# A change to a kernel

A Trainium2 kernel in raw Bass. Each change is traced through the code before it is run; then its result is given, and at the end why.

## The inputs

The reference program's inputs, by name, type and shape:

~~~text
x: float32 [8, 128, 512]
ctx_4096: float32 [8, 128, 512]
fside_Bx32xSxS2_0: float32 [8, 32, 128, 128]
mask_BxSxS2_bk0: bool [8, 128, 128]
L0_attn_up_w: float32 [128, 512]
L0_attn_gate_w: float32 [128, 512]
L0_attn_local_point: float32 [128]
L0_attn_local_approx_output: float32 [512, 128]
L0_attn_fuse_weight: float32 [512, 128, 6]
L0_attn_discount_factor: float32 [6]
L0_attn_ffn_gate_w: float32 [1248, 512]
L0_attn_ffn_up_w: float32 [1248, 512]
L0_attn_ffn_down_w: float32 [512, 1248]
L0_xattn_Wq: float32 [512, 4096]
L0_xattn_Wk: float32 [512, 4096]
L0_xattn_Wv: float32 [512, 4096]
L0_xattn_Wo: float32 [4096, 512]
L0_ffn_W_org: float32 [512, 512]
L0_ffn_lora_down: float32 [8, 512, 64]
L0_ffn_lora_up: float32 [8, 64, 512]
L0_ffn_lora_keys: float32 [8, 128]
L0_ffn_Wq: float32 [128, 512]
L1_attn_qkv_w: float32 [12288, 512]
L1_attn_out_w: float32 [512, 4096]
L1_attn_gate_w: float32 [4096, 512]
L1_attn_norm_w: float32 [4096]
L1_xattn_Wq: float32 [512, 512]
L1_xattn_Wk: float32 [512, 128]
L1_xattn_Wv: float32 [512, 128]
L1_xattn_Wo: float32 [512, 512]
L1_ffn_weight_q3: int8 [8192, 12]
L1_ffn_weight_norm: float32 [8192, 1]
L1_ffn_bias: float32 [512]
~~~

## The kernel

This version passes the check below. Parts that the changes do not touch are left out, as marked.

~~~python
import numpy as np
import concourse.bass as bass
from concourse import mybir
from contextlib import ExitStack
FP32 = mybir.dt.float32
F32R = mybir.dt.float32r
I32 = mybir.dt.int32
U8 = mybir.dt.uint8
ACT = mybir.ActivationFunctionType
ALU = mybir.AluOpType
AX = mybir.AxisListType
P = 128
B, S, D = 8, 128, 512
T = B * S
KC = D // P
HALF = T // 2
HB = B // 2
NSLOT, PIECE = 5, 1024
TAYLOR = 7
FG = 5
FPAD = FG * 256
HG = 16
E, R = 8, 64
KVH, GQ, HD = 8, 4, 16
EPS = 1e-5
MASKED = 1e30
PJ_PER = dict(ln=B, taylor=4, ffn=FG * 8, l0x=HG * 16, l0f=8, l1a=HG * 20, l1xv=4, l1x=4 * KC, l1f=4)
PJ_ORDER = ["ln0", "taylor", "ffn", "ln1", "l0x", "ln2", "l0f", "ln3", "l1a", "ln4", "l1xv", "l1x", "l1f", "ln5"]
# ... lines 29 to 33 left out
L0X_STEPS = [("T", 0), ("F", 0), ("V", 0), ("T", 1), ("F", 1), ("O", 0), ("V", 1), ("T", 2), ("F", 2), ("O", 1),
             ("V", 2), ("T", 3), ("F", 3), ("O", 2), ("V", 3), ("F", 4), ("S", 0), ("O", 3), ("F", 5), ("F", 6),
             ("F", 7)]
L1A_STEPS = [("F", 0), ("V", 0), ("F", 1), ("O", 0), ("V", 1), ("F", 2), ("O", 1), ("V", 2), ("F", 3), ("O", 2),
             ("V", 3), ("F", 4), ("O", 3), ("F", 5), ("S", 0), ("F", 6), ("F", 7), ("F", 8), ("F", 9)]
def halves(engine, groups, half):
    last = groups - 1
# ... lines 41 to 50 left out
    pair(B // 2 - 1, False, True)
def starts(order, per):
    at, out = 0, {}
    for name in order:
        out[name] = at
# ... lines 56 to 62 stand in the diff
TP = dict(l0x=0, l1x=HG * B)
SLOT = dict(
    taylor=[0] * 5,
    ffn=[1, 1, 1],
    l0x=[1 + FG, 1 + FG, 1 + FG, 1],
    l0f=[1 + FG + HG, 1 + FG + HG, 1 + FG + HG, 1 + HG, 1],
    l0f_up=2 + FG + HG,
    l1a=[3 + FG + HG, 2 + FG + HG, 2 + FG + HG, 2 + HG, 2],
    l1x=[3 + FG + 2 * HG, 2 + FG + 2 * HG, 2 + FG + 2 * HG, 2 + 2 * HG, 2 + HG],
    l1x_o=[3 + FG + 2 * HG, 3 + 2 * HG],
)
def build(nc, a):
    ctx = ExitStack()
    with ctx:
        def sb(name, shape, dt=FP32):
            return ctx.enter_context(nc.sbuf_tensor(name, shape, dt))
        def psum(name):
            return ctx.enter_context(nc.psum_tensor(name, [P, 512], FP32))
        def sem(name):
            return ctx.enter_context(nc.semaphore(name))
        RAW = sb("raw", [P, NSLOT, PIECE])
        WH = sb("w_hi", [P, NSLOT, PIECE], F32R)
        WL = sb("w_lo", [P, NSLOT, PIECE], F32R)
        X = sb("x", [P, B, D])
        XTH = sb("xt_hi", [P, KC, T], F32R)
        XTL = sb("xt_lo", [P, KC, T], F32R)
        with ExitStack() as shared:
            Y = shared.enter_context(nc.sbuf_tensor("y", [P, B, D], FP32))
            SQ = shared.enter_context(nc.sbuf_tensor("sumsq", [P, B, 256], FP32))
            G = shared.enter_context(nc.sbuf_tensor("gate", [P, 2, 512], FP32))
            F = shared.enter_context(nc.sbuf_tensor("silu", [P, 2, 512], FP32))
# ... lines 94 to 99 stand in the diff
            FS = shared.enter_context(nc.sbuf_tensor("side", [P, 2, HB, 2, S], FP32))
        KXH = sb("keys_hi", [P, 2, 512], F32R)
        KXL = sb("keys_lo", [P, 2, 512], F32R)
        with ExitStack() as shared:
            M = shared.enter_context(nc.sbuf_tensor("mask_bias", [P, B, S], FP32))
            MI = shared.enter_context(nc.sbuf_tensor("mask_int", [P, B, S // 4], I32))
            QI = shared.enter_context(nc.sbuf_tensor("q3_int", [P, 4, 64, 3], I32))
        VP = sb("values_padded", [P, 2, PIECE], F32R)
        PR = sb("probs", [P, 2, 512])
# ... lines 109 to 123 left out
        CE = sb("coef_exp", [P, 6])
# ... lines 125 to 147 left out
        pj = [psum("pj0"), psum("pj1")]
        sc = [psum("sc0"), psum("sc1")]
        tp = psum("tp")
        pv = psum("pv")
        ou = [psum("ou0"), psum("ou1")]
        consts_in, x_in, fs_in, mask_in = sem("consts_in"), sem("x_in"), [sem("fs_in0"), sem("fs_in1")], sem("mask_in")
        dt_in, out_done = sem("dt_in"), sem("out_done")
        w_in = [sem(f"w_in{s}") for s in range(NSLOT)]
        ta_used = sem("ta_used")
        w_hi = [sem(f"w_hi{s}") for s in range(NSLOT)]
        w_ready = [sem(f"w_ready{s}") for s in range(NSLOT)]
        dve_gate = sem("dve_gate")
        c_in, c_hi, c_ready = [sem("c_in0"), sem("c_in1")], sem("c_hi"), sem("c_ready")
        passed = sem("passed")
        ln_stat, ln_aggr, ln_var, ln_std, ln_rstd, ln_x = (sem(n) for n in
            ("ln_stat", "ln_aggr", "ln_var", "ln_std", "ln_rstd", "ln_x"))
        pj_full, pj_hi, pj_done = sem("pj_full"), sem("pj_hi"), sem("pj_done")
        ou_full, x_done = sem("ou_full"), sem("x_done")
        sc_full, sc_done = sem("sc_full"), sem("sc_done")
        tp_full, pt_hi, tp_done = sem("tp_full"), sem("pt_hi"), sem("tp_done")
        pv_full, ct_hi, pv_done = sem("pv_full"), sem("ct_hi"), sem("pv_done")
        ce_ready, ta_d, ta_k, ta_t, ta_hi, ta_lo = (sem(n) for n in
            ("ce_ready", "ta_d", "ta_k", "ta_t", "ta_hi", "ta_lo"))
        ff_sg, ff_hi, ff_lo = (sem(n) for n in ("ff_sg", "ff_hi", "ff_lo"))
        m_ready, fm_ready = sem("m_ready"), [sem("fm_ready0"), sem("fm_ready1")]
# ... lines 173 to 181 stand in the diff
            ("kr_full", "kr_hi", "kr_lo", "kx_ready", "lx_max", "lx_nm", "lx_exp", "lx_rc", "lx_on"))
        dq, w_deq, bias_added = sem("dq"), sem("w_deq"), sem("bias_added")
        def f32(ap):
            return ap.bitcast(FP32)
        def wslot(t, s, cols):
# ... lines 187 to 198 stand in the diff
            return t[:, m * 512:(m + 1) * 512]
        def q1(t, c):
            return t[:, c * 256:(c + 1) * 256]
        V1 = 1024
        PT1 = V1 + B * P
# ... lines 204 to 207 left out
        TY = [FSF[:, n * 512:(n + 1) * 512] for n in range(4)]
# ... lines 209 to 212 left out
        SG = PR[:, 0, :]
        def part(t, j):
            return t[:, j // 2, (j % 2) * 256:(j % 2 + 1) * 256]
        def score(j):
            return sc[j // 2][:, (j % 2) * 256:(j % 2 + 1) * 256]
        def turned_probs(j):
            return tp[:, (j % 2) * 256:(j % 2 + 1) * 256]
        def nth(base, i, per, j):
            return i * per + (base + j), (base + j) % 2
# ... lines 222 to 226 left out
        def _(sp):
# ... lines 228 to 238 left out
            for dst, name in zip(CONSTS, CONSTS_IN):
                sp.dma_start(dst, a[name]).then_inc(consts_in, 16)
# ... lines 241 to 264 left out
            with sp.Fori(0, HG) as i:
                for s in range(NSLOT):
                    load(s, i + SLOT["l1a"][s], a["l1a_w"][bass.ds(i, 1), s].rearrange("a p n -> (a p) n"))
                sp.wait_ge(sc_done, i * B + 2 + SC["l1a"])
# ... lines 269 to 271 left out
            sp.wait_ge(la_gflo, HG * B)
# ... lines 273 to 276 left out
            for b in range(B):
                sp.wait_ge(x_done, OU["l1f"] + b + 1)
# ... lines 279 to 281 left out
        def _(pool):
            def hold(*waits):
                for s, v in waits:
                    pool.wait_ge(s, v)
                pool.sem_inc(passed, 1)
            def split(s, k, free=None):
                pool.wait_ge(w_in[s], k * 16 + 16)
                hold(*([free] if free else []))
                pool.tensor_tensor(WH[:, s, :], RAW[:, s, :], ONE[:].broadcast_to((P, PIECE)), ALU.mult).then_inc(w_hi[s], 1)
                pool.wait_ge(w_hi[s], k + 1)
                pool.tensor_tensor(WL[:, s, :], RAW[:, s, :], f32(WH[:, s, :]), ALU.subtract).then_inc(w_ready[s], 1)
            def split_ctx(n):
                for c in range(KC):
                    src = FSF[:, (c % 2) * T:(c % 2 + 1) * T]
                    pool.wait_ge(c_in[c % 2], 16 * (2 * n + c // 2 + 1))
                    pool.tensor_tensor(CH[:, c, :], src, ONE[:].broadcast_to((P, T)), ALU.mult).then_inc(c_hi, 1)
                    pool.wait_ge(c_hi, KC * n + c + 1)
                    pool.tensor_tensor(CL[:, c, :], src, f32(CH[:, c, :]), ALU.subtract).then_inc(c_ready, 1)
# ... lines 300 to 325 left out
            pool.memset(Y[:], 0.0).then_inc(y_zero, 1)
            pool.memset(SQ[:], 0.0).then_inc(y_zero, 1)
# ... lines 328 to 345 left out
            def pair(i, first, last):
                def pad_values(bb):
                    hold((pv_full, i * 16 + (PV["l1x"] + 8 * bb - 8)))
                    for t, pad in zip((AH, AL), PADS[bb % 2]):
                        src = f32(t[:, bass.ds(i * 256 + (V1 + bb * P), P)]).rearrange("p (k w) -> p k w", w=HD)
                        pool.tensor_tensor(pad.rearrange("p (k w) -> p k w", w=P)[:, :, 0:HD], src,
                                           ONE[:].unsqueeze(2).broadcast_to((P, KVH, HD)), ALU.mult).then_inc(pad_ready, 1)
                def block_keys(n, part):
# ... lines 354 to 357 left out
                    pool.tensor_tensor(kx[:, n % 2, :].rearrange("p (j s) -> p j s", j=GQ),
                                       keys.unsqueeze(1).broadcast_to((P, GQ, S)),
                                       BM[:].unsqueeze(2).broadcast_to((P, GQ, S)), ALU.mult).then_inc(kx_ready, 1)
# ... lines 361 to 365 left out
                for m in range(16):
                    hold((lx_rc, i * 16 + (m + 1)))
                    p = PR[:, m % 2, :].rearrange("p (h s) -> p h s", h=GQ)
                    pool.tensor_tensor(p, p, RC[:, m % 2 * GQ:(m % 2 + 1) * GQ].unsqueeze(2).broadcast_to((P, GQ, S)),
                                       ALU.mult).then_inc(lx_pn, 1)
# ... lines 371 to 378 left out
        def _(pe):
            def mm3(out, w, x, first=True, last=True):
                (wh, wl), (xh, xl) = w, x
                pe.matmul(out, wh, xh, start=first, stop=False)
                pe.matmul(out, wh, xl, start=False, stop=False)
                return pe.matmul(out, wl, xh, start=False, stop=last)
            def pj_free(n):
                if not isinstance(n, int) or n >= 2:
                    pe.wait_ge(pj_done, n - 1)
# ... lines 388 to 390 left out
            def layer_norm(l):
                for b in range(B):
# ... lines 393 to 397 left out
                    last.then_inc(pj_full, 1)
            def project(fill, w, x, width=512):
# ... lines 400 to 403 left out
                last.then_inc(pj_full, 1)
            def both(ts, f):
                return tuple(f(t) for t in ts)
            XT, C, W, A = (XTH, XTL), (CH, CL), (WH, WL), (AH, AL)
# ... lines 408 to 461 left out
            def l0x_half(now, before):
                for kind, n in L0X_STEPS:
                    if kind in "FS" and now:
                        i, hf = now
                    elif kind in "TVO" and before:
# ... lines 467 to 470 left out
                    if kind == "F" and n < 4:
                        s, x = ((0, XT), (1, C))[n // 2]
                        if hf == 0 and n % 2 == 0:
                            ready(s, i + SLOT["l0x"][s])
                        project(nth(PJ["l0x"], i, 16, hf * 8 + n), wcols(s, n % 2), wide(x, hf))
                    elif kind == "F":
                        if hf == 0 and n == 4:
                            ready(2, i + SLOT["l0x"][2])
                        project(nth(PJ["l0x"], i, 16, hf * 8 + n), rows(C, hf * HB + n - 4), wcols(2, 0, 256, 256), 256)
                    elif kind == "S":
                        pe.wait_ge(pj_done, i * 16 + (PJ["l0x"] + hf * 8 + 4))
# ... lines 482 to 490 stand in the diff
                        pe.wait_ge(tp_done, t + 2)
                        for h in range(2):
                            last = pe.transpose(turned_probs(n)[:, h * S:(h + 1) * S],
                                                part(PR, n)[:, h * S:(h + 1) * S], IDN[:])
                        last.then_inc(tp_full, 1)
                    elif kind == "V":
                        if n == 0:
                            pe.wait_ge(pj_done, i * 16 + (PJ["l0x"] + hf * 8 + 8))
# ... lines 499 to 507 stand in the diff
                        if hf == 0 and n == 0:
                            ready(3, i + SLOT["l0x"][3])
                        pe.wait_ge(pv_done, t + 2)
                        ou_free(m)
                        for h in range(2):
                            last = mm3(ou[bank][:], both(A, lambda t: tile_b(t)[:, h * S:(h + 1) * S]),
# ... lines 514 to 519 left out
            for b in range(B):
                n, bank = nth(OU["l0f"], 0, 0, b)
                pe.wait_ge(pj_done, PJ["ln2"] + b + 1)
                ou_free(n)
                for c in range(KC):
                    last = mm3(ou[bank][:], rows(XT, b)(c), wrows(0)(c), c == 0, c == KC - 1)
# ... lines 526 to 540 left out
            for hf in range(2):
# ... lines 542 to 547 left out
                for b in range(HB):
                    n, bank = nth(OU["l0f"], 0, 0, B + hf * HB + b)
                    ou_free(n)
                    for e in range(KC):
                        s = 4 if e < 2 else 0
                        last = mm3(ou[bank][:], both(A, lambda t: grp(t, e)[:, b * S:(b + 1) * S]),
# ... lines 554 to 556 left out
            def l1a_half(now, before):
                for kind, n in L1A_STEPS:
                    if kind in "FS" and now:
                        i, hf = now
                    elif kind in "VO" and before:
# ... lines 562 to 565 left out
                    if kind == "F" and n < 6:
                        s = (0, 1, 3)[n // 2]
                        if hf == 0 and n % 2 == 0:
                            ready(s, i + SLOT["l1a"][s])
                        project(nth(PJ["l1a"], i, 20, hf * 10 + n), wcols(s, n % 2), wide(XT, hf))
                    elif kind == "F":
                        if hf == 0 and n == 6:
# ... lines 573 to 595 stand in the diff
                        if hf == 0 and n == 0:
                            ready(4, i + SLOT["l1a"][4])
                        pe.wait_ge(la_gflo, t + 1)
                        ou_free(m)
                        for h in range(2):
                            last = mm3(ou[bank][:], both(A, lambda t: tile_b(t)[:, h * S:(h + 1) * S]),
# ... lines 602 to 604 left out
            pe.wait_ge(la_sqa, HG * B + 2)
# ... lines 606 to 610 left out
            ready(4, SLOT["l1x"][4])
            pe.wait_ge(c_ready, 2 * KC)
            for hf in range(2):
                project(nth(PJ["l1xv"], 0, 0, hf), wcols(4, 0), wide(C, hf))
            for s in (2, 3):
                ready(s, SLOT["l1x"][s])
            pe.wait_ge(sc_done, 2 + SC["l1x"])
            pe.wait_ge(x_done, OU["l1x"])
            for hf in range(2):
                if hf:
                    for f in range(2):
# ... lines 622 to 625 left out
                        last.then_inc(pj_full, 1)
# ... lines 627 to 635 left out
            def pair(i, first, last):
# ... lines 637 to 640 left out
                def scores(m):
                    bb, c, u = m // 8 % 2, m // 2 % 4, m % 2
                    n, bank = nth(SC["l1x"], i, 16, m)
                    if m % 16 in (0, 2, 4, 6):
                        pe.wait_ge(pj_done, i * KC + (PJ["l1x"] + m // 16 * KC + c + 1))
# ... lines 646 to 649 left out
                    mm3(sc[bank][:], both(A, lambda t: q1(t, c)[r, bb * S:(bb + 1) * S]),
                        both((KXH, KXL), lambda t: t[r, (m // 2) % 2, :])).then_inc(sc_full, 1)
                def transposes(m):
                    n, bank = nth(TP["l1x"], i, 16, m)
                    pe.wait_ge(lx_pn, i * 16 + (m + 1))
                    pe.wait_ge(tp_done, n + 2)
# ... lines 656 to 658 left out
                def values(m):
# ... lines 660 to 666 left out
                    pe.wait_ge(tp_done, n + 3)
                    mm3(out[:], tuple(t[:, 112 * k:112 * k + P] for t in PADS[bb % 2]),
                        both(A, lambda t: t[:, PT1 + bank * 512:PT1 + (bank + 1) * 512]),
                        k == 0, k == 7).then_inc(pv_full, 1)
                def output(bb):
                    pe.wait_ge(on_done, i * 2 + (2 + bb))
                    pe.wait_ge(x_done, i * 2 + (OU["l1x"] + bb))
# ... lines 674 to 701 left out
            for c in range(KC):
# ... lines 703 to 706 left out
                last.then_inc(pj_full, 1)
            layer_norm(5)
            for b in range(B):
                n, bank = nth(OU["l1f"], 0, 0, b)
                pe.wait_ge(pj_done, PJ["ln5"] + b + 1)
# ... lines 712 to 716 left out
        def _(act):
            def hi(fill, dst, src, scale=1.0):
                act.wait_ge(pj_full, fill[0] + 1)
                act.activation(dst, src, ACT.Copy, scale=scale).then_inc(pj_hi, 1)
# ... lines 721 to 726 left out
            act.sem_inc(lx_exp, 2)
            act.sem_inc(la_sq, 1)
            act.wait_ge(consts_in, 16 * len(CONSTS))
            act.activation(CE[:], DC[:], ACT.Exp, scale=-1.0).then_inc(ce_ready, 1)
            layer_norm(0)
            for hf in range(2):
                for m in range(TAYLOR):
# ... lines 734 to 736 left out
                    act.activation(grp(AH, m), TY[3 * (m % 2)], ACT.Copy,
                                   scale=CE[:, m - 1:m] if m else 1.0).then_inc(ta_hi, 1)
            def ffn_half(now, before):
                for kind, f in FFN_STEPS:
                    if kind == "F" and now:
# ... lines 742 to 744 left out
                        if f % 2 == 0:
                            act.wait_ge(pj_full, n + 1)
                            act.wait_ge(pj_done, n)
                            act.activation(SG, pj[bank][:], ACT.Sigmoid).then_inc(ff_sg, 1)
                        else:
                            act.wait_ge(pj_done, n + 1)
                            if j == 0:
                                act.wait_ge(ou_full, i * B + (OU["ffn"] + hf * HB - HB))
                            act.activation(grp(AH, 2 * hf + j), HF[j], ACT.Copy).then_inc(ff_hi, 1)
            halves(act, FG, ffn_half)
            layer_norm(1)
            def l0x_half(now, before):
                for kind, n in L0X_STEPS:
                    if kind in "FS" and now:
                        i, hf = now
                    elif kind in "TV" and before:
                        i, hf = before
                        t = i * B + (hf * HB + n)
                    else:
                        continue
                    def exps(j):
                        act.wait_ge(sx_nm, i * B + (hf * HB + j + 9))
                        for h in range(2):
                            p = part(PR, j)[:, h * S:(h + 1) * S]
                            last = act.activation(p, p, ACT.Exp, bias=NM[:, j, h:h + 1], accum_out=SU[:, j, h:h + 1])
                        last.then_inc(sx_exp, 1)
# ... lines 771 to 780 stand in the diff
                        exps(0)
# ... lines 782 to 788 stand in the diff
                        act.activation(tile_b(AH), pv[:, 0:256], ACT.Copy).then_inc(ct_hi, 1)
            halves(act, HG, l0x_half)
            layer_norm(2)
            act.wait_ge(lf_v, 3)
            act.activation(LS[:], sc[1][0:B, 0:E], ACT.Exp, bias=LSM[:, 1:2], scale=P ** -0.5,
                           accum_out=LSM[:, 2:3]).then_inc(lf_a, 1)
            for hf in range(2):
                if hf:
                    act.wait_ge(ou_full, OU["l0f"] + B + HB)
                for e in range(KC):
                    n, bank = nth(PJ["l0f"], 0, 0, hf * 4 + e)
                    act.wait_ge(pj_done, n + 1)
                    act.activation(grp(AH, e), TY[bank], ACT.Copy).then_inc(lf_hi, 1)
# ... lines 802 to 817 stand in the diff
                    elif kind == "V" and before:
                        i, hf = before
                        t = i * B + (hf * HB + n)
                    else:
                        continue
                    if kind == "F":
                        m, bank = nth(PJ["l1a"], i, 20, hf * 10 + n)
                        act.wait_ge(pj_full, m + 1)
                        if n in (4, 5):
                            act.wait_ge(pv_done, i * B + (PV["l1a"] + hf * HB + 1))
# ... lines 828 to 844 stand in the diff
                        act.activation(SQT[bank], pv[:, 0:256], ACT.Square).then_inc(la_sq, 1)
# ... lines 846 to 853 stand in the diff
            layer_norm(4)
            for hf in range(2):
                if hf:
                    for f in range(2):
                        fill = nth(PJ["l1xv"], 0, 0, 2 + f)
                        hi(fill, AH[:, V1 + f * HALF:V1 + (f + 1) * HALF], pj[fill[1]][:])
                act.wait_ge(kr_full, hf + 1)
                for m, bank in enumerate(key_banks[hf]):
                    act.activation(CH[:, m, hf * HALF:(hf + 1) * HALF], bank[:], ACT.Copy).then_inc(kr_hi, 1)
            for s in range(2, 4):
                act.wait_ge(w_in[s], (SLOT["l1x_o"][s - 2] + 1) * 16)
                act.activation(WH[:, s, :], RAW[:, s, :], ACT.Copy).then_inc(w_hi[s], 1)
            def pair(i, first, last):
                def queries(f):
                    fill = nth(PJ["l1x"], i, KC, f)
                    hi(fill, q1(AH, f % KC), pj[fill[1]][:, 0:256])
                def exps(m):
                    n, bank = nth(0, i, 16, m)
                    act.wait_ge(lx_nm, n + 1)
                    for h in range(GQ):
                        at = bank * GQ + h
# ... lines 875 to 878 left out
                def heads(bb):
                    act.wait_ge(pv_full, i * 16 + (PV["l1x"] + 8 * bb + 8))
                    act.wait_ge(ou_full, i * 2 + (OU["l1x"] + bb))
                    act.activation(AH[:, ON1:ON1 + 512], (pv, ou[1])[bb % 2][:], ACT.Copy).then_inc(lx_on, 1)
# ... lines 883 to 886 left out
                for m in range(16):
# ... lines 888 to 895 left out
                    act.wait_ge(pv_full, i * 16 + (PV["l1x"] + m - 1))
                    act.activation(AH[:, PT1 + bank * 512:PT1 + (bank + 1) * 512], tp[:], ACT.Copy).then_inc(pt_hi, 1)
# ... lines 898 to 904 left out
            for c in range(KC):
                fill = nth(PJ["l1f"], 0, 0, c)
# ... lines 907 to 909 left out
        def _(dve):
            def lo(fill, hi_at, dst, src, hi_part, scale=None):
                dve.wait_ge(pj_hi, hi_at + 1)
                if scale is None:
                    dve.tensor_tensor(dst, src, f32(hi_part), ALU.subtract).then_inc(pj_done, 1)
                else:
                    dve.scalar_tensor_tensor(dst, src, scale, f32(hi_part), ALU.mult, ALU.subtract).then_inc(pj_done, 1)
            def add_output(n, bank, dst):
                dve.wait_ge(ou_full, n + 1)
                dve.tensor_tensor(dst, dst, ou[bank][:], ALU.add).then_inc(x_done, 1)
# ... lines 920 to 925 left out
            def layer_norm(l):
                if l == 4:
                    dve.wait_ge(la_y, B)
                elif l:
                    dve.wait_ge(x_done, OU[{1: "l0x", 2: "l0f", 3: "l1a", 5: "l1f"}[l]])
# ... lines 931 to 942 left out
                def turned(b):
                    n, bank = nth(PJ[f"ln{l}"], 0, 0, b)
                    at = (slice(None), slice(None), slice(b * S, (b + 1) * S))
                    lo((n, bank), HI[f"ln{l}"] + b, XTL[at], pj[bank][:].rearrange("p (c s) -> p c s", c=KC), XTH[at])
                for b in range(B):
                    if b >= 2:
                        dve.wait_ge(pj_full, PJ[f"ln{l}"] + b - 1)
                    dve.tensor_scalar(PR[:, b % 2, :], X[:, b, :], MV[:, b, 0:1], RS[:, b:b + 1],
                                      ALU.subtract, ALU.mult).then_inc(ln_x, 1)
# ... lines 952 to 955 left out
            def dequantise():
# ... lines 957 to 966 left out
                dve.wait_ge(w_ready[0], SLOT["l1x"][0] + 1)
                dve.wait_ge(w_ready[1], SLOT["l1x"][1] + 1)
# ... lines 969 to 981 left out
                step(dve.tensor_scalar(wf, wf, 1.0 / 7.0, None, ALU.mult))
                step(dve.tensor_tensor(wg, wg, QN2[:].unsqueeze(2).broadcast_to((P, 64, 32)), ALU.mult))
                dve.tensor_tensor(wg, wg, norm.unsqueeze(2).broadcast_to((P, 64, 32)), ALU.subtract).then_inc(w_deq, 1)
            dve.sem_inc(sc_done, 2)
# ... lines 986 to 992 stand in the diff
            dve.wait_ge(ce_ready, 1)
            layer_norm(0)
            def taylor_outputs(hf):
                for b in range(HB):
# ... lines 997 to 999 left out
            for hf in range(2):
                up, delta, keep = TY[0], TY[1], TY[2]
                n0, bank0 = nth(PJ["taylor"], 0, 0, 2 * hf)
                dve.wait_ge(pj_full, n0 + 1)
                if hf:
                    dve.wait_ge(ta_lo, TAYLOR)
                dve.tensor_copy(up, pj[bank0][:]).then_inc(ta_t, 1)
                dve.wait_ge(pj_full, n0 + 2)
                dve.wait_ge(ta_t, hf * TAYLOR + 1)
                dve.tensor_scalar(delta, pj[1 - bank0][:], LP[:], None, ALU.subtract).then_inc(ta_d, 1)
                dve.wait_ge(ta_d, hf + 1)
                dve.tensor_scalar(keep, delta, -2.5, None, ALU.is_ge).then_inc(pj_done, 1)
                dve.wait_ge(pj_done, n0 + 1)
                dve.scalar_tensor_tensor(keep, delta, 2.5, keep, ALU.is_le, ALU.mult).then_inc(pj_done, 1)
                if hf:
                    taylor_outputs(0)
                for m in range(TAYLOR):
                    if m + 1 < TAYLOR:
                        src, dst = TY[3 * (m % 2)], TY[3 * ((m + 1) % 2)]
# ... lines 1019 to 1021 left out
                        if m + 1 == 5:
                            dve.tensor_tensor(dst, src, delta, ALU.mult).then_inc(ta_k, 1)
                            dve.wait_ge(ta_k, hf + 1)
                            dve.tensor_tensor(dst, dst, keep, ALU.mult).then_inc(ta_t, 1)
                        else:
                            dve.tensor_tensor(dst, src, delta, ALU.mult).then_inc(ta_t, 1)
                    dve.wait_ge(ta_hi, hf * TAYLOR + m + 1)
                    if m:
                        dve.scalar_tensor_tensor(grp(AL, m), TY[3 * (m % 2)], CE[:, m - 1:m], f32(grp(AH, m)),
                                                 ALU.mult, ALU.subtract).then_inc(ta_lo, 1)
                    else:
                        dve.tensor_tensor(grp(AL, m), TY[0], f32(grp(AH, m)), ALU.subtract).then_inc(ta_lo, 1)
                if hf:
                    taylor_outputs(1)
            def ffn_half(now, before):
                def chunk_lo(i, hf, j):
                    dve.wait_ge(ff_hi, i * 4 + (2 * hf + j + 1))
                    g = 2 * hf + j
                    dve.tensor_tensor(grp(AL, g), HF[j], f32(grp(AH, g)), ALU.subtract).then_inc(ff_lo, 1)
                for kind, f in FFN_STEPS:
                    if kind == "F" and now:
# ... lines 1043 to 1045 left out
                        if f % 2 == 0:
                            dve.wait_ge(ff_sg, i * 4 + (2 * hf + j + 1))
                            dve.wait_ge(pj_done, n)
                            dve.tensor_tensor(HF[j], pj[bank][:], SG, ALU.mult).then_inc(pj_done, 1)
                            if j:
                                chunk_lo(i, hf, 0)
                        else:
                            dve.wait_ge(pj_full, n + 1)
                            dve.wait_ge(pj_done, n)
                            dve.tensor_tensor(HF[j], HF[j], pj[bank][:], ALU.mult).then_inc(pj_done, 1)
# ... lines 1056 to 1065 left out
            dve.tensor_scalar(MF, MI[:].bitcast(U8).rearrange("p b s -> p (b s)"), -1.0, MASKED,
                              ALU.add, ALU.mult).then_inc(m_ready, 1)
            layer_norm(1)
            def l0x_half(now, before):
                def biased_max(i, hf, j):
# ... lines 1071 to 1073 left out
                    dve.sem_inc(dve_gate, 1)
# ... lines 1075 to 1079 left out
                    last.then_inc(sc_done, 1)
                    dve.wait_ge(sc_done, t + 3)
                    dve.tensor_scalar(NM[:, j, 0:2], MX[:, j, 0:2], -1.0, MASKED / 10,
                                      ALU.mult, ALU.min).then_inc(sx_nm, 1)
                def normalise(i, hf, j):
# ... lines 1085 to 1090 left out
                    p = part(PR, j).rearrange("p (h s) -> p h s", h=2)
                    dve.tensor_tensor(p, p, RC[:, 0:2].unsqueeze(2).broadcast_to((P, 2, S)), ALU.mult).then_inc(sx_pn, 1)
                for kind, n in L0X_STEPS:
                    if kind in "FS" and now:
                        i, hf = now
                    elif kind in "TVO" and before:
                        i, hf = before
                        t = i * B + (hf * HB + n)
# ... lines 1099 to 1111 stand in the diff
                        biased_max(i, hf, 0)
# ... lines 1113 to 1120 stand in the diff
                        dve.wait_ge(ct_hi, t + 1)
                        dve.tensor_tensor(tile_b(AL), pv[:, 0:256], f32(tile_b(AH)), ALU.subtract).then_inc(pv_done, 1)
                    else:
                        m, bank = nth(OU["l0x"], i, B, hf * HB + n)
                        (add_last if isinstance(i, int) and i == HG - 1 else add_output_b)(m, bank, hf * HB + n)
            halves(dve, HG, l0x_half)
            layer_norm(2)
            dve.wait_ge(pj_done, PJ["ln2"] + B)
            for dst, t in ((XM, XTH), (XM2, XTL)):
                dve.tensor_reduce(dst[:].rearrange("p c b -> p (c b)"),
                                  f32(t[:]).rearrange("p c (b s) -> p (c b) s", b=B), axis=AX.X, op=ALU.add).then_inc(lf_sum, 1)
            dve.wait_ge(lf_sum, 2)
            dve.tensor_tensor(XM3[:], XM[:], XM2[:], ALU.add).then_inc(lf_sum, 1)
            for b in range(B):
# ... lines 1135 to 1137 left out
            dve.tensor_scalar(LQT[:], sc[0][:, 0:B], 1.0 / S, None, ALU.mult).then_inc(lf_v, 1)
# ... lines 1139 to 1141 left out
            dve.tensor_scalar(LSM[:, 1:2], LSM[:, 0:1], -P ** -0.5, None, ALU.mult).then_inc(lf_v, 1)
# ... lines 1143 to 1145 left out
            dve.tensor_scalar(LCO[:], LS[:], LSM[:, 3:4], None, ALU.mult).then_inc(lf_v, 1)
# ... lines 1147 to 1151 left out
            for hf in range(2):
                for e in range(KC):
                    n, bank = nth(PJ["l0f"], 0, 0, hf * 4 + e)
                    dve.wait_ge(pj_full, n + 1)
                    dve.tensor_tensor(TY[bank].rearrange("p (b s) -> p b s", b=HB),
                                      pj[bank][:].rearrange("p (b s) -> p b s", b=HB),
                                      LCR[:, e, hf * HB:(hf + 1) * HB].unsqueeze(2).broadcast_to((P, HB, S)),
                                      ALU.mult).then_inc(pj_done, 1)
                    dve.wait_ge(lf_hi, hf * 4 + e + 1)
                    dve.tensor_tensor(grp(AL, e), TY[bank], f32(grp(AH, e)), ALU.subtract).then_inc(lf_lo, 1)
                for b in range(HB):
                    n, bank = nth(OU["l0f"], 0, 0, B + hf * HB + b)
                    add_last(n, bank, hf * HB + b)
# ... lines 1165 to 1186 stand in the diff
                    elif kind in "VO" and before:
                        i, hf = before
                        t = i * B + (hf * HB + n)
                    else:
                        continue
                    if kind == "F":
                        m, bank = nth(PJ["l1a"], i, 20, hf * 10 + n)
                        dve.wait_ge(la_sg, m + (1 - PJ["l1a"]))
                        if n in (4, 5):
                            g = G[:, n - 4, :]
# ... lines 1197 to 1212 stand in the diff
                    elif kind == "V":
                        bank, b = n % 2, hf * HB + n
                        dve.wait_ge(la_sq, t + 2)
                        dve.tensor_tensor(GT[bank].rearrange("p (h s) -> p h s", h=2),
                                          pv[:, 0:256].rearrange("p (h s) -> p h s", h=2),
                                          G[:, :, n * S:(n + 1) * S], ALU.mult).then_inc(pv_done, 1)
# ... lines 1219 to 1226 stand in the diff
            halves(dve, HG, l1a_half)
            dve.wait_ge(la_ss, 1)
            dve.tensor_scalar(SS[:], tp[:, 0:B], 1.0 / (2 * HG * P), EPS, ALU.mult, ALU.add).then_inc(la_v, 1)
            dve.wait_ge(la_a, 1)
            dve.reciprocal(YR[:], SSD[:]).then_inc(la_v, 1)
            dve.wait_ge(la_v, 2)
            for b in range(B):
                dve.scalar_tensor_tensor(X[:, b, :], Y[:, b, :], YR[:, b:b + 1], X[:, b, :],
                                         ALU.mult, ALU.add).then_inc(la_y, 1)
            layer_norm(4)
            for hf in range(2):
                n, bank = nth(PJ["l1xv"], 0, 0, hf)
                dve.wait_ge(pj_full, n + 1)
                dve.tensor_copy(TY[hf], pj[bank][:]).then_inc(pj_done, 1)
            dequantise()
            for hf in range(2):
                if hf:
                    for f in range(2):
                        fill = nth(PJ["l1xv"], 0, 0, 2 + f)
                        at = slice(V1 + f * HALF, V1 + (f + 1) * HALF)
                        lo(fill, HI["l1xv"] + f, AL[:, at], pj[fill[1]][:], AH[:, at])
                at = slice(hf * HALF, (hf + 1) * HALF)
                for m, bank in enumerate(key_banks[hf]):
                    dve.wait_ge(kr_hi, hf * KC + m + 1)
                    dve.tensor_tensor(CL[:, m, at], bank[:], f32(CH[:, m, at]), ALU.subtract).then_inc(kr_lo, 1)
            for s in range(2, 4):
                dve.wait_ge(w_hi[s], SLOT["l1x_o"][s - 2] + 1)
                dve.tensor_tensor(WL[:, s, :], RAW[:, s, :], f32(WH[:, s, :]), ALU.subtract).then_inc(w_ready[s], 1)
            def pair(i, first, last):
                def queries(f):
                    fill = nth(PJ["l1x"], i, KC, f)
                    lo(fill, i * KC + (HI["l1x"] + f), q1(AL, f % KC), pj[fill[1]][:, 0:256], q1(AH, f % KC))
                def row_max(m):
                    n, bank = nth(SC["l1x"], i, 16, m)
# ... lines 1261 to 1263 left out
                    dve.wait_ge(lx_max, i * 16 + (m + 1))
                    dve.tensor_scalar(NM[:, bank, :], MX[:, bank, :], -HD ** -0.5, None, ALU.mult).then_inc(lx_nm, 1)
                def row_recip(m):
                    dve.wait_ge(lx_exp, i * 16 + (m + 3))
# ... lines 1268 to 1274 stand in the diff
                def heads(bb):
                    dve.wait_ge(lx_on, i * 2 + (bb + 1))
                    at = slice(ON1, ON1 + 512)
                    dve.tensor_tensor(AL[:, at], (pv, ou[1])[bb % 2][:], f32(AH[:, at]), ALU.subtract).then_inc(on_done, 1)
                def add(bb):
                    n = i * 2 + (OU["l1x"] + bb)
# ... lines 1281 to 1311 left out
            for c in range(KC):
                fill = nth(PJ["l1f"], 0, 0, c)
# ... lines 1314 to 1325 left out
def kernel(**inputs):
# ... lines 1327 to 1336 left out
    for dst, src in zip(fp, (g[L0 + "ffn_gate_w"], g[L0 + "ffn_up_w"], g[L0 + "ffn_down_w"].T)):
# ... lines 1338 to 1346 left out
    l0x = np.stack([in_cols(g[X0 + n].T) for n in ("Wq", "Wk", "Wv")] + [out_rows(g[X0 + "Wo"])], 1)
# ... lines 1348 to 1352 left out
    l1a = np.stack([in_cols(qkv[n]) for n in range(3)] + [in_cols(g[L1 + "gate_w"]), out_rows(g[L1 + "out_w"].T)], 1)
# ... lines 1354 to 1358 left out
    l1x = np.concatenate([square(g[X1 + "Wq"]), square(wk), blocks(wv).reshape(1, P, PIECE), square(wo)])
# ... lines 1360 to 1388 left out
~~~

## The check

Each version is built for the chip and then run in the instruction-level simulator with its race detector on. The run must end, and the outputs must be finite and agree with the reference within bounds. A version can fail by a data race, a semaphore race, a deadlock, NaN or inf, wrong values, a read of memory that it has not written, or a refusal by the build. The simulator fills memory that was never written with NaN and refuses most reads of bytes that still belong to an earlier tile.

## Change 1, to the kernel above

~~~diff
--- before.py
+++ after.py
@@ -56,7 +56,7 @@
         at += per["ln" if name[:2] == "ln" else name]
     return out
 PJ = starts(PJ_ORDER, PJ_PER)
-HI = starts(PJ_ORDER, {k: v if k in ("ln", "l0x", "l1x", "l1f") else 2 if k == "l1xv" else 0 for k, v in PJ_PER.items()})
+HI = starts(PJ_ORDER, {k: v if k in ("ln", "l1x", "l1f") else 2 if k == "l1xv" else 0 for k, v in PJ_PER.items()})
 OU = starts(OU_ORDER, OU_PER)
 SC = dict(l0x=0, l1a=HG * B, l1x=2 * HG * B)
 PV = dict(l0x=0, l1a=HG * B, l1x=2 * HG * B)
@@ -94,6 +94,10 @@
         CH = sb("ctx_hi", [P, KC, T], F32R)
         CL = sb("ctx_lo", [P, KC, T], F32R)
         NA = 3840
+        with ExitStack() as shared:
+            QK = shared.enter_context(nc.sbuf_tensor("queries_keys", [P, 4, 512], FP32))
+            VT = shared.enter_context(nc.sbuf_tensor("values", [P, HB, 256], FP32))
+            TA = shared.enter_context(nc.sbuf_tensor("probs_turned", [P, 2, 256], FP32))
         AH = sb("act_hi", [P, NA], F32R)
         AL = sb("act_lo", [P, NA], F32R)
         with ExitStack() as shared:
@@ -173,9 +177,8 @@
         sx_nm, sx_exp, sx_sm, sx_rc, sx_pn = (sem(n) for n in ("sx_nm", "sx_exp", "sx_sm", "sx_rc", "sx_pn"))
         lf_sum, lf_pe, lf_v, lf_a, lf_hi, lf_lo = (sem(n) for n in
             ("lf_sum", "lf_pe", "lf_v", "lf_a", "lf_hi", "lf_lo"))
-        y_zero, la_sg, la_hi, la_lo, la_sdhi, la_sdlo, la_sq, la_sqa, la_gfhi, la_gflo = (
-            sem(n) for n in ("y_zero", "la_sg", "la_hi", "la_lo", "la_sdhi", "la_sdlo", "la_sq",
-                             "la_sqa", "la_gfhi", "la_gflo"))
+        y_zero, la_sg, la_sq, la_sqa, la_gfhi, la_gflo = (
+            sem(n) for n in ("y_zero", "la_sg", "la_sq", "la_sqa", "la_gfhi", "la_gflo"))
         la_ss, la_v, la_a, la_y = sem("la_ss"), sem("la_v"), sem("la_a"), sem("la_y")
         pads_zero, pad_ready, on_done, lx_pn = (sem(n) for n in ("pads_zero", "pad_ready", "on_done", "lx_pn"))
         kr_full, kr_hi, kr_lo, kx_ready, lx_max, lx_nm, lx_exp, lx_rc, lx_on = (sem(n) for n in
@@ -187,12 +190,8 @@
             return t[:, s, :].rearrange("p (c n) -> p c n", n=cols)
         def wpair(t, s, cols):
             return t[:, s:s + 2, :].rearrange("p s (c n) -> p (s c) n", n=cols)
-        def qk(t, which, h):
-            return t[:, (2 * which + h) * 512:(2 * which + h + 1) * 512]
-        def vt(t, j):
-            return t[:, 2048 + j * 256:2048 + (j + 1) * 256]
-        def tile_a(t, n=0):
-            return t[:, 3072 + n * 256:3328 + n * 256]
+        def heads_of(which, h, j):
+            return QK[:, 2 * which + h, j * S:(j + 1) * S]
         def tile_b(t):
             return t[:, 3584:3840]
         def grp(t, m):
@@ -482,9 +481,8 @@
                         pe.wait_ge(sc_done, i * B + (hf * HB + 2))
                         for j in range(HB):
                             for h in range(2):
-                                last = mm3(score(j)[:, h * S:(h + 1) * S],
-                                           both(A, lambda t: qk(t, 0, h)[:, j * S:(j + 1) * S]),
-                                           both(A, lambda t: qk(t, 1, h)[:, j * S:(j + 1) * S]))
+                                last = pe.matmul(score(j)[:, h * S:(h + 1) * S], heads_of(0, h, j), heads_of(1, h, j),
+                                                 start=True, stop=True)
                             last.then_inc(sc_full, 1)
                     elif kind == "T":
                         pe.wait_ge(sx_pn, t + 1)
@@ -499,9 +497,8 @@
                         pe.wait_ge(tp_done, t + 3)
                         pe.wait_ge(pv_done, t + 1)
                         for h in range(2):
-                            last = mm3(pv[:, h * S:(h + 1) * S],
-                                       both(A, lambda t: vt(t, n)[:, h * S:(h + 1) * S]),
-                                       both(A, lambda t: tile_a(t)[:, h * S:(h + 1) * S]))
+                            last = pe.matmul(pv[:, h * S:(h + 1) * S], VT[:, n, h * S:(h + 1) * S],
+                                             TA[:, n % 2, h * S:(h + 1) * S], start=True, stop=True)
                         last.then_inc(pv_full, 1)
                     else:
                         m, bank = nth(OU["l0x"], i, B, hf * HB + n)
@@ -573,23 +570,21 @@
                             ready(2, i + SLOT["l1a"][2])
                         project(nth(PJ["l1a"], i, 20, hf * 10 + n), rows(XT, hf * HB + n - 6), wcols(2, 0, 256, 256), 256)
                     elif kind == "S":
-                        pe.wait_ge(la_lo, i * 16 + (hf * 8 + 6))
+                        pe.wait_ge(pj_done, i * 20 + (PJ["l1a"] + hf * 10 + 4))
                         pe.wait_ge(sc_done, i * B + (SC["l1a"] + hf * HB + 2))
                         for j in range(HB):
                             for h in range(2):
-                                last = mm3(score(j)[:, h * S:(h + 1) * S],
-                                           both(A, lambda t: qk(t, 1, h)[:, j * S:(j + 1) * S]),
-                                           both(A, lambda t: qk(t, 0, h)[:, j * S:(j + 1) * S]))
+                                last = pe.matmul(score(j)[:, h * S:(h + 1) * S], heads_of(1, h, j), heads_of(0, h, j),
+                                                 start=True, stop=True)
                             last.then_inc(sc_full, 1)
                     elif kind == "V":
                         if n == 0:
-                            pe.wait_ge(la_lo, i * 16 + (hf * 8 + 10))
-                        pe.wait_ge(la_sdlo, t + 1)
+                            pe.wait_ge(pj_done, i * 20 + (PJ["l1a"] + hf * 10 + 10))
+                        pe.wait_ge(sc_done, t + (SC["l1a"] + 3))
                         pe.wait_ge(pv_done, t + (PV["l1a"] + 1))
                         for h in range(2):
-                            last = mm3(pv[:, h * S:(h + 1) * S],
-                                       both(A, lambda t: vt(t, n)[:, h * S:(h + 1) * S]),
-                                       both(A, lambda t: tile_a(t, n % 2)[:, h * S:(h + 1) * S]))
+                            last = pe.matmul(pv[:, h * S:(h + 1) * S], VT[:, n, h * S:(h + 1) * S],
+                                             part(PR, n)[:, h * S:(h + 1) * S], start=True, stop=True)
                         last.then_inc(pv_full, 1)
                     else:
                         m, bank = nth(OU["l1a"], i, B, hf * HB + n)
@@ -771,10 +766,11 @@
                     if kind == "F":
                         fill = nth(PJ["l0x"], i, 16, hf * 8 + n)
                         bank = pj[fill[1]]
+                        act.wait_ge(pj_full, fill[0] + 1)
                         if n < 4:
-                            hi(fill, qk(AH, n // 2, n % 2), bank[:], S ** -0.5 if n < 2 else 1.0)
+                            act.activation(QK[:, n, :], bank[:], ACT.Copy, scale=S ** -0.5 if n < 2 else 1.0).then_inc(pj_done, 1)
                         else:
-                            hi(fill, vt(AH, n - 4), bank[:, 0:256])
+                            act.activation(VT[:, n - 4, :], bank[:, 0:256], ACT.Copy).then_inc(pj_done, 1)
                         if n in (6, 7):
                             exps(n - 4)
                     elif kind == "S":
@@ -782,7 +778,7 @@
                         exps(1)
                     elif kind == "T":
                         act.wait_ge(tp_full, t + 1)
-                        act.activation(tile_a(AH), turned_probs(n), ACT.Copy).then_inc(pt_hi, 1)
+                        act.activation(TA[:, n % 2, :], turned_probs(n), ACT.Copy).then_inc(tp_done, 1)
                     else:
                         act.wait_ge(pv_full, t + 1)
                         act.wait_ge(ou_full, t + OU["l0x"])
@@ -802,16 +798,6 @@
             layer_norm(3)
             act.wait_ge(y_zero, 2)
             def l1a_half(now, before):
-                def tile_hi(i, hf, j):
-                    t = i * B + (hf * HB + j)
-                    act.wait_ge(sc_done, t + (SC["l1a"] + 3))
-                    act.wait_ge(pv_full, t + (PV["l1a"] - 1))
-                    act.activation(tile_a(AH, j % 2), part(PR, j), ACT.Copy).then_inc(la_sdhi, 1)
-                def fill_hi(i, hf, f):
-                    x = f if f < 4 else f - 2
-                    act.wait_ge(pj_done, i * 20 + (PJ["l1a"] + hf * 10 + f + 1))
-                    dst = qk(AH, f // 2, f % 2) if f < 4 else vt(AH, f - 6)
-                    act.activation(dst, F[:, x % 2, 0:dst.shape[1]], ACT.Copy).then_inc(la_hi, 1)
                 for kind, n in L1A_STEPS:
                     if kind in "FS" and now:
                         i, hf = now
@@ -828,17 +814,9 @@
                             act.activation(G[:, n - 4, :], pj[bank][:], ACT.Sigmoid).then_inc(la_sg, 1)
                         else:
                             x = n if n < 4 else n - 2
-                            act.wait_ge(la_lo, i * 16 + (hf * 8 + x + 1))
                             w = 512 if n < 4 else 256
                             act.activation(F[:, x % 2, 0:w], pj[bank][:, 0:w], ACT.Sigmoid).then_inc(la_sg, 1)
-                        if n not in (0, 5, 6):
-                            fill_hi(i, hf, n - 1)
-                        if n == 9:
-                            fill_hi(i, hf, 9)
-                    elif kind == "S":
-                        tile_hi(i, hf, 0)
-                        tile_hi(i, hf, 1)
-                    else:
+                    elif kind == "V":
                         bank = n % 2
                         act.wait_ge(pv_full, t + (PV["l1a"] + 1))
                         act.wait_ge(la_sqa, t + 1)
@@ -846,8 +824,6 @@
                         act.wait_ge(pv_done, t + (PV["l1a"] + 2))
                         act.wait_ge(ou_full, t + OU["l1a"])
                         act.activation(tile_b(AH), GT[bank], ACT.Copy).then_inc(la_gfhi, 1)
-                        if n < 2:
-                            tile_hi(i, hf, n + 2)
             halves(act, HG, l1a_half)
             act.wait_ge(la_v, 1)
             act.activation(SSD[:], SS[:], ACT.Sqrt).then_inc(la_a, 1)
@@ -986,7 +962,6 @@
             dve.sem_inc(tp_done, 2)
             dve.sem_inc(pv_done, 1)
             dve.sem_inc(sx_nm, B)
-            dve.sem_inc(la_lo, 2)
             dve.sem_inc(la_sqa, 2)
             dve.sem_inc(on_done, 1)
             dve.wait_ge(x_in, 32)
@@ -1099,13 +1074,6 @@
                     else:
                         continue
                     if kind == "F":
-                        fill = nth(PJ["l0x"], i, 16, hf * 8 + n)
-                        at = i * 16 + (HI["l0x"] + hf * 8 + n)
-                        bank = pj[fill[1]]
-                        if n < 4:
-                            lo(fill, at, qk(AL, n // 2, n % 2), bank[:], qk(AH, n // 2, n % 2), S ** -0.5 if n < 2 else None)
-                        else:
-                            lo(fill, at, vt(AL, n - 4), bank[:, 0:256], vt(AH, n - 4))
                         if n in (5, 6):
                             biased_max(i, hf, n - 3)
                     elif kind == "S":
@@ -1113,8 +1081,6 @@
                         biased_max(i, hf, 1)
                         normalise(i, hf, 0)
                     elif kind == "T":
-                        dve.wait_ge(pt_hi, t + 1)
-                        dve.tensor_tensor(tile_a(AL), turned_probs(n), f32(tile_a(AH)), ALU.subtract).then_inc(tp_done, 1)
                         if n + 1 < HB:
                             normalise(i, hf, n + 1)
                     elif kind == "V":
@@ -1165,22 +1131,12 @@
             layer_norm(3)
             dve.wait_ge(y_zero, 2)
             def l1a_half(now, before):
-                def fill_lo(i, hf, f):
-                    x = f if f < 4 else f - 2
-                    at = (lambda t: qk(t, f // 2, f % 2)) if f < 4 else (lambda t: vt(t, f - 6))
-                    dve.wait_ge(la_hi, i * 16 + (hf * 8 + x + 1))
-                    dve.tensor_tensor(at(AL), F[:, x % 2, 0:at(AL).shape[1]], f32(at(AH)), ALU.subtract).then_inc(la_lo, 1)
                 def decayed(i, hf, j):
                     t = i * B + (hf * HB + j)
                     if hf == 0 and j == 0:
                         dve.wait_ge(dt_in, i * 16 + 16)
                     dve.wait_ge(sc_full, i * B + (SC["l1a"] + hf * HB + 2 * (j // 2) + 2))
                     dve.tensor_tensor(part(PR, j), score(j), DT[:], ALU.mult).then_inc(sc_done, 1)
-                def tile_lo(i, hf, j):
-                    t = i * B + (hf * HB + j)
-                    dve.wait_ge(la_sdhi, t + 1)
-                    dve.tensor_tensor(tile_a(AL, j % 2), part(PR, j), f32(tile_a(AH, j % 2)),
-                                      ALU.subtract).then_inc(la_sdlo, 1)
                 for kind, n in L1A_STEPS:
                     if kind in "FS" and now:
                         i, hf = now
@@ -1197,16 +1153,11 @@
                             dve.tensor_scalar(g, g, NW[:, bass.ds(i * 2 + (n - 4), 1)], None, ALU.mult).then_inc(pj_done, 1)
                         else:
                             x = n if n < 4 else n - 2
-                            w = 512 if n < 4 else 256
-                            dve.tensor_tensor(F[:, x % 2, 0:w], F[:, x % 2, 0:w], pj[bank][:, 0:w],
-                                              ALU.mult).then_inc(pj_done, 1)
-                        if n not in (0, 5, 6):
-                            fill_lo(i, hf, n - 1)
+                            dst = QK[:, n, :] if n < 4 else VT[:, n - 6, :]
+                            w = dst.shape[1]
+                            dve.tensor_tensor(dst, F[:, x % 2, 0:w], pj[bank][:, 0:w], ALU.mult).then_inc(pj_done, 1)
                         if n in (6, 7):
-                            tile_lo(i, hf, n - 6)
                             decayed(i, hf, n - 4)
-                        if n == 9:
-                            fill_lo(i, hf, 9)
                     elif kind == "S":
                         decayed(i, hf, 0)
                         decayed(i, hf, 1)
@@ -1219,8 +1170,6 @@
                         dve.tensor_tensor(SQ[:, b, :], SQ[:, b, :], SQT[bank], ALU.add).then_inc(la_sqa, 1)
                         dve.wait_ge(la_gfhi, t + 1)
                         dve.tensor_tensor(tile_b(AL), GT[bank], f32(tile_b(AH)), ALU.subtract).then_inc(la_gflo, 1)
-                        if n < 2:
-                            tile_lo(i, hf, n + 2)
                     else:
                         m, bank = nth(OU["l1a"], i, B, hf * HB + n)
                         add_output(m, bank, Y[:, hf * HB + n, :])
@@ -1268,7 +1217,7 @@
                     at = slice(m % 2 * GQ, (m % 2 + 1) * GQ)
                     dve.reciprocal(RC[:, at], SUMS[:, at]).then_inc(lx_rc, 1)
                 def turned_lo(m):
-                    n, bank = nth(TP["l1x"], i, 16, m)
+                    n, bank = nth(0, i, 16, m)
                     dve.wait_ge(pt_hi, n + 1)
                     at = slice(PT1 + bank * 512, PT1 + (bank + 1) * 512)
                     dve.tensor_tensor(AL[:, at], tp[:], f32(AH[:, at]), ALU.subtract).then_inc(tp_done, 1)
~~~

### Trace

1. Hunks in order.
- `HI` drops "l0x", so `pj_hi` bases after l0x shrink.
- QK, VT and TA are new FP32 buffers in a closed stack before AH.
- `la_hi`, `la_lo`, `la_sdhi` and `la_sdlo` disappear.
- `qk`/`vt`/`tile_a` disappear and `heads_of` is new.
- PE l0x S and V become single FP32 matmuls.
- PE l1a S and V do likewise, with waits on `pj_done` and `sc_done`.
- ACT l0x F now writes QK/VT and increments `pj_done`. ACT T writes TA and increments `tp_done`.
- ACT l1a loses `tile_hi`, `fill_hi` and the `la_lo` wait.
- DVE loses its seed of `la_lo`, the l0x `lo` calls and the T subtraction.
- DVE l1a writes the products to QK/VT.
- `turned_lo` counts `pt_hi` from 0.

2. Space and overlay. QK is 4·512·4 = 8192 bytes, VT 4096, TA 2048: 14336 in total. AH is 3840·4 = 15360. The stack closes before AH is made, so the three lie over AH columns 0..3583. `tile_b` is 3584:3840 and stays outside. No partition grows.

3. Do overlaid AH users collide? l0f writes `grp(AH, e)` and PE reads it. DVE then does `add_last` for every output and layer_norm(3), which waits on `x_done`, before its first QK write. In l0x the writer is ACT, as before, and each write follows a `pj_full` from a PE queue that finishes in order. The later AH writes of l1x follow layer_norm(4), which waits for all `la_y`. These are ordered.

4. Operands. QK, VT, TA and PR are FP32 in SBUF and each matmul has both sides FP32, K=128, M=128, N=128, with `start=True, stop=True` into a closed group. Two heads use disjoint columns of one bank, each complete in itself, so clearing written bits loses nothing. Products in FP32 need no hi/lo pair. Legal.

5. F reuse in l1a without `la_lo`. Fill n=2 writes F[:,0], last read by DVE at n=0. ACT waits `pj_full` m+1, and PE fill m waited `pj_done` ≥ m−1, which counts fill m−2. For n=6, x=4, the last user of slot 0 is n=2, older still. For n=0 of the next half the last user is n=8, which is exactly m−2. For n=1 it is n=9, also m−2. Every trip closes by `pe.wait_ge(pj_done, n - 1)`.

6. QK/VT in l1a. S waits `pj_done` base+4, fills 0..3, then reads. Next half, DVE F0 writes QK after `la_sg`, after PE's F0, after PE's S. VT[n−6] at F6 comes after PE's V3 in L1A_STEPS ("V",3 then "F",4). V waits base+10, all ten fills. PR part j is read by V j, and `decayed` rewrites it after `sc_full` of the next S, which PE issues after V3. V waits `sc_done` t+3 with a seed of 2: tile t is counted. Ordered.

7. TA. T n waits `tp_full`, and V n waits `tp_done` t+3, seed 2, so tile t's copy counts. T2 rewrites slot 0: PE's V0 precedes PE's T2 in the queue. `tp_done` after l0x is 2+128, as TP["l1x"]=128 needs. Parity of `nth(0, i, 16, m)` matches 128, and `pt_hi` now has only the l1x increments. Counts close.

8. DVE l0x without the `pt_hi` wait. Does `normalise(n+1)` overwrite `RC[:, 0:2]` while the former multiply reads it? Formerly `pt_hi` implied `sx_pn` of n. Now, in the printed lines, only queue order remains. VectorE is a strict FIFO whose held next operation does not start before the pipe empties, and this is a write after a read, where the stale case named by the Trainium skill (VectorE page) is a read after a write. Lines 1085 to 1090 are left out. A small doubt remains. PR rewriting by `biased_max` depends on the scores of the new S, behind all T in PE order, though its wait is not printed.

9. `pj_done` changes hands. ln1 increments it on DVE through `lo`, and l0x now increments it on ACT: `act.activation(QK[:, n, :], ...).then_inc(pj_done, 1)`. Let n0 = PJ["l0x"]. PE's F0, fill n0, waits `pj_done` ≥ n0−1: ln1 tiles 0..6 have been subtracted, tile 7 (fill n0−1) need not have been. wide(XT, 0) needs tiles 0..3 only. ACT then waits `pj_full` ≥ n0+1, which says PE finished, and increments. ACT's own last layer-norm step only gave `pj_hi` to DVE. It does not wait for DVE's subtraction of tile 7.

10. What can follow? PE's F1, fill n0+1, waits `pj_done` ≥ n0. Before the change only DVE's tile 7 could bring it there. Now either DVE's tile 7 or ACT's fill n0 can bring n0−1 to n0. Fill n0+1 uses the bank of fill n0−1, which DVE may still be reading. So one wait can be met by two unordered increments, and a bank overwrite lies behind it.

11. Does something else order them? PE's `ready(0, ...)` concerns weights. A full wait on `pj_done` might stand in lines 408 to 461, which are left out. Printed phases such as l0f wait per tile on `pj_done`. After l0f only lines 554 to 556 stand before `l1a_half`, where the rest of a matmul, its increment and layer_norm(3) must fit, so l1a appears to rely on `pj_free` alone. No hunk adds a wait for n0 before l0x, and none was needed while one engine made all increments.

12. Later handover, ACT to DVE at ln2. V waits `pj_done` for all eight fills of the half, outputs follow, DVE waits for `x_done` of l0x before ln2. All 256 ACT increments precede. That side is ordered. `tp_done` likewise: DVE's seed comes long before ACT's first copy, and l1x comes long after.

13. Weighing. Space, overlay, F reuse and the counts close. What stays open is the ln1 to l0x handover of `pj_done`: printed lines order neither increment after the other, and the wait for n0 accepts both. Its bank overwrite would be a data race only if ACT really ran first, which takes a full projection, so the semaphore race should be reported first. The forecast is a semaphore race, tempered by the unseen lines before `l0x_half`.

Verdict before the run: it fails with a semaphore race (chance of passing: 38 in 100).

### Result

The version failed with a semaphore race.

~~~text
SemaphoreRace: Activation (I-5528) increments semaphore 137:pj_done from 60 to 61 and is not ordered after PE (I-1757)'s wait for it >= 60, which can be met by DVE (I-7157) (incremented it to 60) and also by this update: on hardware the wait may pass after either.
~~~

## Trying a fix

Steps 9 to 11 found this: `PJ["l0x"]` is 8+4+40+8 = 60. PE's F1 waits `pj_done` >= 60; DVE's tile 7 subtraction brings 60, and Activation's first QK copy increments without waiting for it. Activation must wait for 60 before l0x.

~~~diff
--- before.py
+++ after.py
@@ -784,4 +784,5 @@
                         act.wait_ge(ou_full, t + OU["l0x"])
                         act.activation(tile_b(AH), pv[:, 0:256], ACT.Copy).then_inc(ct_hi, 1)
+            act.wait_ge(pj_done, PJ["l0x"])
             halves(act, HG, l0x_half)
             layer_norm(2)
~~~

Every Activation increment of `pj_done` now follows DVE's sixtieth, so no PE wait up to 60 can be met by the wrong engine. DVE reaches 60 without any l0x work, so no cycle arises, and no count moves. The handover back at ln2 is ordered through the outputs. The remaining risk is a fault hidden behind the first, most of all the reuse of `RC[:, 0:2]` by successive `normalise` calls on DVE. Chance of passing: 82 in 100.

The patched version passed the check.

The run confirms the cause: one wait ends the report and uncovers no second fault. It was not run on a chip. The patch cures the fault by adding the missing order. It gives up only the overlap of ScalarE's first l0x copy with VectorE's end of `layer_norm(1)`. The `RC[:, 0:2]` risk did not show, which proves nothing for a chip. The printed code shows no other place to mend.

## Why change 1 failed

For a wait for at least a count, an uncounted increment is safe if ordered after the wait or after the counted increments. Before the change VectorE made both increments, in order.

A chip could be harmed: fill 61 writes the `pj` bank of fill 59, which VectorE may still read. The Trainium skill's PSUM page says such a collision raises an error and that colliding readers mostly get wrong data. A whole projection against one subtraction makes it unlikely.

The trace in hindsight. The forecast of a semaphore race was right, and steps 9 and 10 decided it. Step 11 rested partly on left-out lines; the message settles that nothing there ordered the pair. Step 8 left a doubt about `RC` and lines 1085 to 1090. The patched version keeps that code and the check reports nothing there, which does not settle the chip. Step 12's count holds: the last half's V waits for 15·16 + 60 + 8 + 8 = 316, which includes all 256 ScalarE increments, so the handover at ln2 needs no further wait.

To carry over. When a change moves a shared counting semaphore's increments to another engine, take each wait around the handover and check that every increment of the new engine that the wait does not count is ordered after the wait, or after the increments that the wait counts. A wait that allows one fill of slack, as `pj_free` does, did not give that order here.
